# A change to a kernel

A Trainium2 kernel in Tile for eight cores. Each change is traced through the code before it is run; then its result is given, and at the end why.

## The inputs

From the reference program:

~~~python
kernel_name = 'mk_prb_d1_jaxref_r8_678f8f'
_drawn_inputs = setup_float32
def setup_float32(seed: int=0):
    np.random.seed(seed)
    _w = jnp.asarray
    def _L0_attn_setup():
        import jax, jax.numpy as jnp
        import numpy as np
        B, T, H = (4, 512, 256)
        G_EPS = 0.5
        LN_EPS = 1e-05
        INIT_STD = 0.02
        def _g_log(x):
            return jnp.where(x >= 0, jnp.log(jax.nn.relu(x) + G_EPS), -jax.nn.softplus(-x))
        key = jax.random.key(0)
        ks = jax.random.split(key, 4)
        return {'hidden_states': jax.random.normal(ks[0], (B, T, H), jnp.float32), 'W_z': jax.random.normal(ks[1], (H, H), jnp.float32) * INIT_STD, 'b_z': jnp.zeros((H,), jnp.float32), 'W_h': jax.random.normal(ks[2], (H, H), jnp.float32) * INIT_STD, 'b_h': jnp.zeros((H,), jnp.float32), 'ln_w': jnp.ones((H,), jnp.float32), 'ln_b': jnp.zeros((H,), jnp.float32), 'h0': jax.random.normal(ks[3], (H,), jnp.float32) * INIT_STD}
    _L0_attn_in = _L0_attn_setup()
    def _L0_ffn_setup():
        import jax, jax.numpy as jnp
        import numpy as np
        NUM_EXPERTS = 8
        TOP_K = 2
        HIDDEN = 256
        FFN = 704
        BATCH, SEQ = (2, 128)
        key = jax.random.key(0)
        ks = jax.random.split(key, 5)
        scale = 0.02
        hidden_states = jax.random.normal(ks[0], (BATCH, SEQ, HIDDEN), dtype=jnp.float32)
        w_gate = jax.random.normal(ks[1], (NUM_EXPERTS, HIDDEN), dtype=jnp.float32) * scale
        w1 = jax.random.normal(ks[2], (NUM_EXPERTS, FFN, HIDDEN), dtype=jnp.float32) * scale
        w2 = jax.random.normal(ks[3], (NUM_EXPERTS, HIDDEN, FFN), dtype=jnp.float32) * scale
        w3 = jax.random.normal(ks[4], (NUM_EXPERTS, FFN, HIDDEN), dtype=jnp.float32) * scale
        return {'hidden_states': hidden_states, 'w_gate': w_gate, 'w1': w1, 'w2': w2, 'w3': w3}
    _L0_ffn_in = _L0_ffn_setup()
    _d = {'L0_attn_hidden_states': _L0_attn_in['hidden_states'], 'L0_attn_W_z': _L0_attn_in['W_z'], 'L0_attn_b_z': _L0_attn_in['b_z'], 'L0_attn_W_h': _L0_attn_in['W_h'], 'L0_attn_b_h': _L0_attn_in['b_h'], 'L0_attn_ln_w': _L0_attn_in['ln_w'], 'L0_attn_ln_b': _L0_attn_in['ln_b'], 'L0_attn_h0': _L0_attn_in['h0'], 'L0_ffn_w_gate': _L0_ffn_in['w_gate'], 'L0_ffn_w1': _L0_ffn_in['w1'], 'L0_ffn_w2': _L0_ffn_in['w2'], 'L0_ffn_w3': _L0_ffn_in['w3']}
    _x0 = _d['L0_attn_hidden_states']
    _d['L0_attn_hidden_states'] = jax.random.normal(jax.random.fold_in(jax.random.key(0), 1), (2, 1024, 256), dtype=_x0.dtype)
    del _x0
    return _d
def setup_float32(seed=0):
    import zlib
    import numpy as np
    out = dict(_drawn_inputs(seed))
    spreads = {'L0_attn_b_z': (0.0, 1.18),
     'L0_attn_b_h': (0.0, 0.939),
     'L0_attn_ln_w': (1.0, 0.2),
     'L0_attn_ln_b': (0.0, 0.389)}
    factors = {'L0_attn_h0': 64.0,
     'L0_ffn_w_gate': 6.286,
     'L0_ffn_w1': 5.52,
     'L0_ffn_w2': 5.451,
     'L0_ffn_w3': 5.452,
     'L0_attn_W_h': 6.592}
    for name, (base, spread) in spreads.items():
        noise = np.random.default_rng([zlib.crc32(name.encode()), seed]).standard_normal(out[name].shape)
        drawn = base * np.exp(spread * noise) if base else spread * noise
        out[name] = jnp.asarray(drawn.astype(out[name].dtype))
    for name, factor in factors.items():
        out[name] = (out[name] * factor).astype(out[name].dtype)
    return out
def setup_inputs():
    return {k: jnp.asarray(v).astype(jnp.bfloat16) for k, v in setup_float32(0).items()}
~~~

## The kernel

This version passes the check below.

~~~python
import numpy as np
import concourse.bass as bass
from concourse import mybir
from concourse.replica_groups import PhysicalAddress, get_dma_mask_from_physical, logical_to_physical_core_id
from contextlib import ExitStack
G = [list(range(8))]
C = 96
NTOT = 2 * 1025 * 256
UNB = (NTOT / (NTOT - 1)) ** 0.5
BF = mybir.dt.bfloat16
F32 = mybir.dt.float32
F32R = mybir.dt.float32r
U32 = mybir.dt.uint32
A = mybir.AluOpType
AF = mybir.ActivationFunctionType
AX = mybir.AxisListType
ET = mybir.EngineType
ENGS = mybir.ALL_ENGINES
LNEXP = "natural_log_exp_and_others"
SILU = "silu_and_others"
def input_shard_spec():
    return {"L0_attn_hidden_states": (("core_a",), ("core_b", "hbm"), None)}
def kernel(tc, ins, outs):
    nc = tc.nc
    V, S, PE, GP, SY = nc.vector, nc.scalar, nc.tensor, nc.gpsimd, nc.sync
    x = ins["L0_attn_hidden_states"]
    out = outs[0]
    with ExitStack() as ctx:
        wk = ctx.enter_context(tc.sbuf_pool(name="wk", bufs=1))
        gp = ctx.enter_context(tc.sbuf_pool(name="gp", bufs=4))
        gc = ctx.enter_context(tc.sbuf_pool(name="gc", bufs=6))
        ps_l = ctx.enter_context(tc.psum_pool(name="ps_l", bufs=1))
        ps_b = ctx.enter_context(tc.psum_pool(name="ps_b", bufs=7))
        ctx.enter_context(tc.manual_schedule())
        def T(shape, dt, name):
            return wk.tile(shape, dt, name=name)
        def pb(shape, dt=F32):
            return ps_b.tile(shape, dt, name="pb")
        xt = T([128, 2, 256], BF, "xt")
        S.dma_start(out=xt[:], in_=x[0].rearrange("(n p) d -> p n d", p=128))
        S.preload_act_table_set(LNEXP)
        pid = SY.partition_id()
        w1, w2, w3 = ins["L0_ffn_w1"], ins["L0_ffn_w2"], ins["L0_ffn_w3"]
        mine = lambda w: w[bass.ds(pid, 1), :, :].rearrange("a r c -> (a r) c")
        wa = T([128, 2, 2, 704], BF, "wa")
        wb = T([128, 6, 256], BF, "wb")
        SY.dma_start_transpose(out=wa[:, :, 0, :], in_=mine(w3))
        SY.dma_start_transpose(out=wa[:, :, 1, :], in_=mine(w1))
        SY.dma_start_transpose(out=wb[:, 0:5, :], in_=mine(w2)[:, 0:640])
        w2r = T([128, 2, 64], BF, "w2r")
        SY.dma_start(out=w2r[:], in_=mine(w2)[:, 640:704].rearrange("(h p) f -> p h f", p=128))
        wg = T([128, 256], BF, "wg")
        brow = T([128, 2, 256], BF, "brow")
        epsc = T([128, 1], F32, "epsc")
        onesb = T([128, 256], BF, "onesb")
        V.memset(onesb[:], 1.0)
        V.memset(wg[:], 0.0)
        V.memset(brow[:], 0.0)
        V.memset(epsc[:], 1e-5)
        negb = T([128, 256], BF, "negb")
        V.memset(negb[:], -1.0)
        finf = [T([128, 8, 128], F32, f"fin{n}") for n in range(2)]
        fin = [f[:].bitcast(BF) for f in finf]
        V.memset(finf[0][:], 0.0)
        S.dma_start(out=wg[0:8, :], in_=ins["L0_ffn_w_gate"][:, :])
        wz = T([128, 2, 256], BF, "wz")
        wh = T([128, 2, 256], BF, "wh")
        S.dma_start(out=wz[:], in_=ins["L0_attn_W_z"][:, :].rearrange("(h p) d -> p h d", p=128))
        S.dma_start(out=brow[0:1, 0, :], in_=ins["L0_attn_b_z"][:].unsqueeze(0))
        S.dma_start(out=wh[:], in_=ins["L0_attn_W_h"][:, :].rearrange("(h p) d -> p h d", p=128))
        S.dma_start(out=brow[0:1, 1, :], in_=ins["L0_attn_b_h"][:].unsqueeze(0))
        h0 = T([128, 2], BF, "h0")
        SY.dma_start(out=h0[:], in_=ins["L0_attn_h0"][:].rearrange("(h p) -> p h", p=128))
        tab = np.full((8, 9), -1e30, np.float32)
        tab[:, 8] = 0.0
        for r in range(8):
            for q in range(8):
                if q // 4 == r // 4 and q < r:
                    tab[r, q] = 0.0
        table = nc.inline_tensor(tab, name="carry_mask")
        cmask = T([128, 9], F32, "cmask")
        SY.dma_start(out=cmask[:], in_=table[bass.ds(pid, 1), :].to_broadcast([128, 9]))
        lnw = T([128, 256], BF, "lnw")
        lnb = T([128, 256], BF, "lnb")
        SY.dma_start(out=lnw[:], in_=ins["L0_attn_ln_w"][:].unsqueeze(0).to_broadcast([128, 256]))
        SY.dma_start(out=lnb[:], in_=ins["L0_attn_ln_b"][:].unsqueeze(0).to_broadcast([128, 256]))
        onesf = T([128, 256], F32, "onesf")
        onesr = T([128, 128], F32R, "onesr")
        identr = T([128, 128], F32R, "identr")
        onesn = T([128, 128], F32, "onesn")
        ident = T([128, 128], BF, "ident")
        identf = T([128, 128], F32, "identf")
        triSf = T([128, 128], F32R, "triSf")
        triS = T([128, 128], BF, "triS")
        iot = T([128, C, 8], BF, "iot")
        iota8 = T([128, 8], F32, "iota8")
        GP.affine_select(out=ident[:], in_=onesb[:, 0:128], pattern=[[-1, 128]], compare_op=A.is_equal, fill=0.0, base=0, channel_multiplier=1)
        GP.affine_select(out=triS[:], in_=onesb[:, 0:128], pattern=[[1, 128]], compare_op=A.is_gt, fill=0.0, base=0, channel_multiplier=-1)
        GP.iota(out=iota8[:], pattern=[[1, 8]], base=0, channel_multiplier=0, allow_small_or_imprecise_dtypes=True)
        GP.iota(out=iot[:], pattern=[[1, C], [0, 8]], base=1, channel_multiplier=0, allow_small_or_imprecise_dtypes=True)
        GP.memset(onesf[:], 1.0)
        GP.affine_select(out=triSf[:], in_=onesb[:, 0:128], pattern=[[1, 128]], compare_op=A.is_gt, fill=0.0, base=0, channel_multiplier=-1)
        GP.tensor_copy(identf[:], ident[:])
        GP.tensor_copy(identr[:], ident[:])
        GP.tensor_copy(onesr[:], onesb[:, 0:128])
        GP.memset(onesn[:], 512 / NTOT)
        ntri = T([128, 256], F32R, "ntri")
        gt = T([128, 6, 2, 4 * C], BF, "gt")
        mhalf = T([128, 1], F32, "mhalf")
        GP.memset(mhalf[:], -0.5)
        zero = T([128, 256], F32, "zero")
        GP.memset(zero[:], 0.0)
        GP.memset(gt[0:64, 5], 0.0)
        GP.memset(wb[0:64, 5, :], 0.0)
        def warm(k):
            p = pb([128, 256])
            for _ in range(k):
                PE.matmul(p[:], lhsT=onesb[:, 0:128], rhs=onesb[:], start=True, stop=True)
        warm(10)
        st = T([128, 2, 6], F32, "st")
        mv = T([128, 2, 2], F32, "mv")
        for n in range(2):
            V.bn_stats(out=st[:, n, :], in_=xt[:, n, :])
        for n in range(2):
            V.bn_aggr(out=mv[:, n, :], in_=st[:, n, :])
        rstd = T([128, 2], F32, "rstd")
        pxT = pb([128, 2, 256], BF)
        for n in range(2):
            for dk in range(2):
                PE.transpose(pxT[:, dk, n * 128 : (n + 1) * 128], xt[:, n, dk * 128 : (dk + 1) * 128], ident[:])
        xT = T([128, 2, 256], BF, "xT")
        V.tensor_copy(xT[:], pxT[:])
        S.activation(rstd[:], mv[:, :, 1], AF.Ln, bias=epsc[:])
        S.activation(rstd[:], rstd[:], AF.Exp, scale=-0.5)
        pg_ = pb([128, 2, 128], BF)
        for dk in range(2):
            PE.transpose(pg_[:, dk, :], wg[:, dk * 128 : (dk + 1) * 128], ident[:])
        warm(2)
        wgT = T([128, 2, 8], BF, "wgT")
        V.tensor_copy(wgT[:], pg_[:, :, 0:8])
        lg = pb([128, 3, 8])
        for dk in range(2):
            PE.matmul(lg[:, 2, :], lhsT=onesb[:, 0:128], rhs=wgT[:, dk, :], start=dk == 0, stop=dk == 1)
        for n in range(2):
            for dk in range(2):
                PE.matmul(lg[:, n, :], lhsT=xT[:, dk, n * 128 : (n + 1) * 128], rhs=wgT[:, dk, :], start=dk == 0, stop=dk == 1)
        gs = T([128, 8], F32, "gs")
        xn = T([128, 2, 256], BF, "xn")
        for n in range(2):
            V.tensor_scalar(out=xn[:, n, :], in0=xt[:, n, :], scalar1=mv[:, n, 0:1], scalar2=rstd[:, n : n + 1], op0=A.subtract, op1=A.mult)
        V.tensor_copy(gs[:], lg[:, 2, :])
        def transpose4(src, name):
            p = pb([128, 2, 256], BF)
            for h in range(2):
                for dk in range(2):
                    PE.transpose(p[:, dk, h * 128 : (h + 1) * 128], src[:, h, dk * 128 : (dk + 1) * 128], ident[:])
            t = T([128, 2, 256], BF, name)
            S.copy(t[:], p[:])
            return t
        wzT = transpose4(wz, "wzT")
        warm(1)
        kz = pb([128, 2, 256])
        kh = pb([128, 2, 256])
        pxt = pb([128, 2, 256], BF)
        for n in range(2):
            for dk in range(2):
                PE.transpose(pxt[:, dk, n * 128 : (n + 1) * 128], xn[:, n, dk * 128 : (dk + 1) * 128], ident[:])
        xnT = T([128, 2, 256], BF, "xnT")
        S.copy(xnT[:], pxt[:])
        whT = transpose4(wh, "whT")
        lo_ = T([128, 2, 8], F32, "logits")
        t8 = T([128, 2, 8], F32, "t8")
        ix = T([128, 2, 8], U32, "ix")
        ixf = T([128, 2, 2], F32, "ixf")
        m0 = T([128, 2, 8], F32, "m0")
        m1 = T([128, 2, 8], F32, "m1")
        mask = T([128, 2, 8], BF, "mask")
        dl = T([128, 2, 8], F32, "dl")
        for n in range(2):
            V.scalar_tensor_tensor(out=lo_[:, n, :], in0=gs[:], scalar=mv[:, n, 0:1], in1=lg[:, n, :], op0=A.mult, op1=A.subtract, reverse1=True)
        for n in range(2):
            V.max(out=t8[:, n, :], in_=lo_[:, n, :])
        for n in range(2):
            V.max_index(out=ix[:, n, :], in_max=t8[:, n, :], in_values=lo_[:, n, :])
        V.tensor_copy(ixf[:], ix[:, :, 0:2])
        i8b = iota8[:].unsqueeze(1).to_broadcast([128, 2, 8])
        V.tensor_tensor(out=m0[:], in0=i8b, in1=ixf[:, :, 0:1].to_broadcast([128, 2, 8]), op=A.is_equal)
        V.tensor_tensor(out=m1[:], in0=i8b, in1=ixf[:, :, 1:2].to_broadcast([128, 2, 8]), op=A.is_equal)
        V.tensor_tensor(out=mask[:], in0=m0[:], in1=m1[:], op=A.add)
        for n in range(2):
            V.tensor_scalar(out=dl[:, n, :], in0=lo_[:, n, :], scalar1=t8[:, n, 0:1], scalar2=rstd[:, n : n + 1], op0=A.subtract, op1=A.mult)
        ex = T([128, 2, 8], F32, "ex")
        exm = T([128, 2, 8], F32, "exm")
        den = T([128, 2], F32, "den")
        rden = T([128, 2], F32, "rden")
        wt = T([128, 2, 8], BF, "wt")
        def proj(k, wT, i, hs=(0, 1)):
            for h in hs:
                for dk in range(2):
                    PE.matmul(k[:, h, :], lhsT=wT[:, dk, h * 128 : (h + 1) * 128], rhs=xnT[:, dk, :], start=h == 0 and dk == 0, stop=False, skip_group_check=True)
                PE.matmul(k[:, h, :], lhsT=brow[:, i, h * 128 : (h + 1) * 128], rhs=onesb[:], start=False, stop=True, skip_group_check=True)
        proj(kz, wzT, 0)
        pos = pb([128, 3, 8])
        PE.matmul(pos[:, 0, :], lhsT=triS[:], rhs=mask[:, 0, :], start=True, stop=True)
        PE.matmul(pos[:, 1, :], lhsT=onesb[:, 0:128], rhs=mask[:, 0, :], start=True, stop=False)
        PE.matmul(pos[:, 1, :], lhsT=triS[:], rhs=mask[:, 1, :], start=False, stop=True)
        pm = T([128, 2, 8], BF, "pm")
        V.scalar_tensor_tensor(out=pm[:], in0=pos[:, 0:2, :], scalar=1.0, in1=mask[:], op0=A.add, op1=A.mult)
        for n in range(2):
            PE.matmul(pos[:, 2, :], lhsT=onesb[:, 0:128], rhs=mask[:, n, :], start=n == 0, stop=n == 1)
        proj(kh, whT, 1)
        Bx = pb([128, 2, 256])
        proj(Bx, wzT, 0)
        kzf = kz[:].rearrange("p h t -> p (h t)")
        khf = kh[:].rearrange("p h t -> p (h t)")
        P = T([128, 2, C, 8], BF, "P")
        def onehot(n):
            V.tensor_tensor(out=P[:, n, :, :], in0=iot[:], in1=pm[:, n, :].unsqueeze(1).to_broadcast([128, C, 8]), op=A.is_equal)
        onehot(0)
        cmax = T([128, 1], F32, "cmax")
        flag = T([128, 1], mybir.dt.int32, "flag")
        wov = T([128, 8, 2], F32, "wov")
        V.tensor_reduce(out=cmax[:], in_=pos[:, 2, :], axis=AX.X, op=A.max)
        onehot(1)
        wr = T([128, 2, 128], BF, "wr")
        xnf = T([128, 2, 256], F32, "xnf")
        for n in range(2):
            GP.tensor_scalar(out=xnf[:, n, :], in0=xt[:, n, :], scalar1=mv[:, n, 0:1], scalar2=rstd[:, n : n + 1], op0=A.subtract, op1=A.mult)
        for wi in range(2):
            GP.tensor_copy(wr[:, :, wi * 64 : wi * 64 + 64], wa[:, :, wi, 640:704])
        GP.affine_select(out=ntri[:], in_=negb[:], pattern=[[1, 256]], compare_op=A.is_ge, fill=0.0, base=0, channel_multiplier=-1)
        GP.memset(finf[1][:], 0.0)
        xres = T([128, 2, 256], F32R, "xres")
        GP.tensor_copy(xres[:], xt[:])
        l = T([128, 512], F32, "l")
        xm = T([128, 512], F32, "xm")
        rl = T([128, 512], F32, "rl")
        l2 = T([128, 512], F32, "l2")
        sp = T([128, 2, 256], F32R, "sp")
        S.activation(l[:], kzf, AF.Abs)
        S.activation(ex[:], dl[:], AF.Exp)
        S.activation(l[:], l[:], AF.Exp, scale=-1.0)
        S.activation(l[:], l[:], AF.Ln, bias=1.0)
        V.tensor_tensor(out=exm[:], in0=ex[:], in1=mask[:], op=A.mult)
        V.tensor_scalar(out=xm[:], in0=khf, scalar1=0.0, scalar2=None, op0=A.min)
        V.tensor_scalar(out=rl[:], in0=khf, scalar1=0.0, scalar2=None, op0=A.max)
        S.activation(l2[:], xm[:], AF.Exp)
        for h in range(2):
            S.activation(rl[:, h * 256 : h * 256 + 256], rl[:, h * 256 : h * 256 + 256], AF.Ln, bias=1.0, scale=2.0)
            S.activation(l2[:, h * 256 : h * 256 + 256], l2[:, h * 256 : h * 256 + 256], AF.Ln, bias=1.0)
        V.tensor_reduce(out=den[:], in_=exm[:], axis=AX.X, op=A.add)
        for h in range(2):
            V.scalar_tensor_tensor(out=sp[:, h, :], in0=kz[:, h, :], scalar=0.0, in1=l[:, h * 256 : h * 256 + 256], op0=A.max, op1=A.add)
        V.reciprocal(rden[:], den[:])
        V.tensor_scalar(out=flag[:], in0=cmax[:], scalar1=C + 0.5, scalar2=None, op0=A.is_gt)
        V.tensor_tensor(out=wt[:], in0=exm[:], in1=rden[:].unsqueeze(2).to_broadcast([128, 2, 8]), op=A.mult)
        xg = T([128, 8, 2, C], BF, "xg")
        rx = T([128, 8, 2, C], BF, "rx")
        pgs = {}
        pgb = {}
        for n in range(2):
            for c in range(2):
                for dk in range(2):
                    if n == 0:
                        pgb[c, dk] = pb([128, 512])
                        pgs[c, dk] = pgb[c, dk][:, 0 : 4 * C].rearrange("p (s e) -> p s e", e=8)
                    PE.matmul(pgs[c, dk], lhsT=xn[:, n, dk * 128 : (dk + 1) * 128], rhs=P[:, n, c * (C // 2) : (c + 1) * (C // 2), :], start=n == 0, stop=n == 1)
        PE.matmul(Bx[:, 0, :], lhsT=triSf[:], rhs=sp[:, 0, :], start=False, stop=True, skip_group_check=True)
        PE.matmul(Bx[:, 1, :], lhsT=onesr[:], rhs=sp[:, 0, :], start=False, stop=False, skip_group_check=True)
        PE.matmul(Bx[:, 1, :], lhsT=triSf[:], rhs=sp[:, 1, :], start=False, stop=True, skip_group_check=True)
        for c in range(2):
            for dk in range(2):
                (S.copy if c == 1 else V.tensor_copy)(xg[:, :, dk, c * (C // 2) : (c + 1) * (C // 2)].rearrange("p e s -> p s e"), pgs[c, dk])
        wtx = T([128, 2, 16, 8], BF, "wtx")
        S.copy(wtx[:], wt[:].unsqueeze(2).to_broadcast([128, 2, 16, 8]))
        gv = T([128, 512], F32, "gv")
        with tc.collective(replica_groups=G, shared_outs=[rx[:]], sems=1) as cc:
            GP.tensor_tensor(out=gv[:, 0:256], in0=rl[:, 0:256], in1=xm[:, 0:256], op=A.add)
            GP.tensor_tensor(out=gv[:, 0:256], in0=gv[:, 0:256], in1=l2[:, 0:256], op=A.subtract)
            GP.tensor_tensor(out=gv[:, 256:512], in0=rl[:, 256:512], in1=xm[:, 256:512], op=A.add)
            i = cc.remote_dma_broadcast_einops(rx[:], xg[:], remote_sem=cc.sems[0], rearrange="R p S k f -> S p R k f")
            cc.wait_inc(cc.sems[0], i, acquire=[rx[:]])
        V.scalar_tensor_tensor(out=wov[:].rearrange("p e n -> p n e"), in0=pm[:], scalar=C + 0.5, in1=wt[:], op0=A.is_gt, op1=A.mult)
        g0 = T([128, 4, 2], F32, "g0")
        V.tensor_scalar(out=g0[:, 0, :], in0=h0[:], scalar1=0.0, scalar2=None, op0=A.min)
        V.tensor_scalar(out=g0[:, 1, :], in0=h0[:], scalar1=0.0, scalar2=None, op0=A.max)
        S.activation(g0[:, 2, :], g0[:, 0, :], AF.Exp)
        S.activation(g0[:, 2, :], g0[:, 2, :], AF.Ln, bias=1.0)
        S.activation(g0[:, 1, :], g0[:, 1, :], AF.Ln, bias=1.0, scale=2.0)
        PT = T([128, 2, 7, 128], BF, "PT")
        def weigh(n):
            GP.tensor_tensor(out=PT[:, n, 0:6, :], in0=PT[:, n, 0:6, :], in1=PT[:, n, 6, :].unsqueeze(1).to_broadcast([128, 6, 128]), op=A.mult)
        def ptrans(n, bank):
            p = bank.bitcast(BF)[:, 0:896].rearrange("p (k t) -> p k t", k=7)
            for k in range(6):
                PE.transpose(p[:, k, :], P[:, n, 16 * k : 16 * k + 16, :].rearrange("p s e -> p (s e)"), ident[:])
            PE.transpose(p[:, 6, :], wtx[:, n, :, :].rearrange("p s e -> p (s e)"), ident[:])
            return p
        pw2 = pb([64, 256], BF)
        for h in range(2):
            PE.transpose(pw2[:, h * 128 : (h + 1) * 128], w2r[:, h, :], ident[:])
        S.copy(wb[64:128, 5, :], pw2[:])
        pts = [ptrans(0, pb([128, 512])[:]), ptrans(1, pgb[0, 0][:])]
        S.copy(PT[:, 0], pts[0])
        M = T([128, 2, 257], F32, "M")
        V.memset(M[:, :, 0:1], -1e30)
        dd = T([128, 2, 2, 256], F32, "dd")
        Ss = T([128, 2, 256], F32, "Ss")
        lnS = T([128, 2, 256], F32R, "lnS")
        ag = T([128, 9, 2, 2], F32, "ag")
        le = T([128, 2, 2], F32, "le")
        V.memset(ag[:, 8, :, 1], 1.0)
        GP.tensor_tensor(out=g0[:, 0, :], in0=g0[:, 0, :], in1=g0[:, 2, :], op=A.subtract)
        GP.tensor_tensor(out=g0[:, 0, :], in0=g0[:, 0, :], in1=g0[:, 1, :], op=A.add)
        GP.tensor_copy(ag[:, 8, :, 0], g0[:, 0, :])
        u = T([128, 2, 256], F32, "u")
        V.tensor_tensor(out=u[:, 0, :], in0=Bx[:, 0, :], in1=gv[:, 0:256], op=A.add)
        fn = {k: T([128, 6, 256], BF, f"fn{k}") for k in (1, 3)}
        fn2 = T([128, 2, 704], BF, "fn2")
        fT = T([128, 6, 6, 128], BF, "fT")
        fs = T([128, 2, 256], BF, "fs")
        fg = T([128, 6, 256], BF, "fg")
        fy = T([128, 256], F32, "fy")
        wsh = T([128, 7, 2], F32, "wsh")
        lhT = ps_l.tile([128, 2, 256], F32, name="lhT")
        lhf = lhT[:].rearrange("p n f -> p (n f)")
        pu = lhT
        p = lhf.bitcast(BF)[:, 0:768].rearrange("p (k f) -> p k f", k=6)
        ovf = nc.values_load(flag[0:1, 0:1], engines=ENGS, min_val=0, max_val=1)
        with tc.If(ovf > 0):
            S.preload_act_table_set(SILU)
            with tc.For_i(0, 8, 1) as e:
                for k, w in ((1, w1), (3, w3)):
                    SY.dma_start(out=fn[k][:, 0:5, :], in_=w[bass.ds(e, 1), 0:640, :].rearrange("a (j p) d -> p (a j) d", p=128))
                    SY.dma_start(out=fn[k][0:64, 5, :], in_=w[bass.ds(e, 1), 640:704, :].rearrange("a p d -> p (a d)"))
                SY.dma_start(out=fn2[:], in_=w2[bass.ds(e, 1), :, :].rearrange("a (h p) f -> p (a h) f", p=128))
                for j in range(6):
                    z = 128 if j < 5 else 64
                    f = slice(j * 128, j * 128 + z)
                    for h in range(2):
                        PE.transpose(p[:, h, 0:z], fn[1][0:z, j, h * 128 : (h + 1) * 128], ident[0:z, 0:z])
                        PE.transpose(p[:, 2 + h, 0:z], fn[3][0:z, j, h * 128 : (h + 1) * 128], ident[0:z, 0:z])
                        PE.transpose(p[0:z, 4 + h, :], fn2[:, h, f], ident[:])
                    if j < 5:
                        S.copy(fT[:, j], p)
                    else:
                        S.copy(fT[:, j, 0:4, 0:z], p[:, 0:4, 0:z])
                        S.copy(fT[0:z, j, 4:6, :], p[0:z, 4:6, :])
                    for k in range(2):
                        for dk in range(2):
                            PE.matmul(pu[0:z, k, :], lhsT=fT[:, j, 2 * k + dk, 0:z], rhs=xnT[:, dk, :], start=k == 0 and dk == 0, stop=dk == 1, skip_group_check=True)
                    S.activation(fs[0:z, 0, :], pu[0:z, 0, :], AF.Silu)
                    S.copy(fs[0:z, 1, :], pu[0:z, 1, :])
                    GP.tensor_tensor(out=fg[0:z, j, :], in0=fs[0:z, 0, :], in1=fs[0:z, 1, :], op=A.mult)
                for n in range(2):
                    for j in range(6):
                        z = 128 if j < 5 else 64
                        PE.matmul(pu[:, n, :], lhsT=fg[0:z, j, n * 128 : (n + 1) * 128], rhs=fT[0:z, j, 4:6, :], start=j == 0, stop=j == 5)
                    S.activation(fy[:], pu[:, n, :], AF.Copy, scale=wov[:, 0, n : n + 1])
                    GP.tensor_tensor(out=xres[:, n, :], in0=fy[:], in1=xres[:, n, :], op=A.add)
                GP.tensor_copy(wsh[:], wov[:, 1:8, :])
                GP.tensor_copy(wov[:, 0:7, :], wsh[:])
            S.preload_act_table_set(LNEXP)
        S.copy(PT[:, 1], pts[1])
        for n in range(2):
            PE.matmul(lhT[:, n, :], lhsT=sp[:, 0, n * 128 : (n + 1) * 128], rhs=ntri[:], start=n == 0, stop=False, skip_group_check=True)
            PE.matmul(lhT[:, n, 128:256], lhsT=sp[:, 1, n * 128 : (n + 1) * 128], rhs=ntri[:, 0:128], start=False, stop=False, skip_group_check=True)
        for h in range(2):
            if h == 1:
                V.tensor_tensor(out=u[:, 1, :], in0=Bx[:, 1, :], in1=gv[:, 256:512], op=A.add)
                V.tensor_tensor(out=u[:, 1, :], in0=u[:, 1, :], in1=l2[:, 256:512], op=A.subtract)
            V.tensor_tensor_scan(out=M[:, h, 1:257], data0=u[:, h, :], data1=u[:, h, :], initial=-1e30, op0=A.max, op1=A.max)
            GP.tensor_tensor(out=dd[:, h, 0, :], in0=M[:, h, 0:256], in1=M[:, h, 1:257], op=A.subtract)
        for h in range(2):
            V.tensor_tensor(out=dd[:, h, 1, :], in0=u[:, h, :], in1=M[:, h, 1:257], op=A.subtract)
        sg = T([128, 9, 2], F32, "sg")
        sq0 = T([128, 2], F32, "sq0")
        ys = T([128, 6, 256], BF, "ys")
        def g1o(g, j, k1, k3=None):
            o = 64 if j == 5 else 0
            p1 = K[k1][o:128, 0 : 4 * C]
            p3 = K[k3][:, 0 : 4 * C] if j < 5 else K[k1][0:64, 0 : 4 * C]
            return p1, p3, o, g, j
        def g1q(g, j, p, k):
            pp = K[k][:, 0 : 4 * C]
            for dk in range(2):
                w = wa[:, dk, 1 - p, j * 128 : (j + 1) * 128] if j < 5 else wr[:, dk, :]
                PE.matmul(pp, lhsT=w, rhs=rx[:, :, dk, 48 * g : 48 * g + 48].rearrange("p r (k s) -> p k r s", s=16), start=dk == 0, stop=dk == 1)
        def g1s(p1, p3, o, g, j):
            s1 = gp.tile([128, 4 * C], BF, name="s1")
            S.activation(s1[o:128], p1, AF.Silu)
            return s1, p3, o, g, j
        def g1m(s1, p3, o, g, j):
            V.tensor_tensor(out=gt[o:128, j, g, :], in0=s1[o:128], in1=p3, op=A.mult)
        def g1v(*a):
            g1m(*g1s(*a))
        def g1d(p1, p3, o, g, j, eng=V.tensor_copy):
            c3 = gc.tile([128, 4 * C], BF, name="c3")
            eng(c3[o:128], p3)
            return p1, c3[o:128], o, g, j
        def g2q(k0, k1):
            return [K[k0][:, 0:256], K[k1][:, 0:256], K[k1][:, 256:512]]
        def g2c(q, g, cs, first=(), last=False, ts=(0, 1, 2)):
            for c in cs:
                for t in ts:
                    PE.matmul(q[t], lhsT=gt[:, c, g, t * 128 : (t + 1) * 128], rhs=wb[:, c, :], start=t in first and c == cs[0], stop=last and c == cs[-1], skip_group_check=True)
        def alltoall(g):
            with tc.collective(replica_groups=G, shared_outs=[ry[:, 3 * g : 3 * g + 3, :]], sems=1) as cc:
                i = cc.remote_dma_broadcast_einops(ry[:, 3 * g : 3 * g + 3, :], ys[:, 3 * g : 3 * g + 3, :], remote_sem=cc.sems[0], rearrange="R (S a) k f -> S (a R) k f")
                cc.wait_inc(cc.sems[0], i, acquire=[ry[:, 3 * g : 3 * g + 3, :]])
        ry = T([128, 6, 256], BF, "ry")
        K = [pb([128, 512]) for k in range(7)]
        K = K[2:5] + [K[5], K[0], K[6], K[1]]
        for j in range(3):
            g1q(0, j, 1, j)
        for j in range(3):
            g1q(0, j, 0, 3 + j)
        g1q(0, 5, 0, 6)
        a = {j: g1o(0, j, 3 + j, j) for j in range(3)}
        a[5] = g1o(0, 5, 6)
        a[3], a[4] = g1o(0, 3, 0, 1), g1o(0, 4, 2, 3)
        for j in range(2):
            a[j] = g1d(*a[j], eng=S.copy)
        a[2] = g1d(*a[2])
        g1q(0, 3, 0, 0)
        g1q(0, 3, 1, 1)
        g1q(0, 4, 0, 2)
        for h in range(2):
            S.activation(dd[:, h, :, :], dd[:, h, :, :], AF.Exp)
        S.preload_act_table_set(SILU)
        weigh(0)
        for h in range(2):
            V.tensor_tensor_scan(out=Ss[:, h, :], data0=dd[:, h, 0, :], data1=dd[:, h, 1, :], initial=0.0, op0=A.mult, op1=A.add)
            if h == 0:
                V.tensor_copy(le[:, :, 0], M[:, :, 256])
        V.tensor_copy(le[:, :, 1], Ss[:, :, 255])
        with tc.collective(replica_groups=G, shared_outs=[ag[:, 0:8]], sems=1) as cc:
            i = cc.remote_dma_broadcast_einops(ag[:, 0:8], le[:], remote_sem=cc.sems[0], repeat="R p h f -> S p R h f")
            cc.wait_inc(cc.sems[0], i, acquire=[ag[:, 0:8]])
        V.tensor_reduce(out=sg[:, 8, 0:1], in_=g0[:, 0, :], axis=AX.X, op=A.add)
        V.tensor_tensor(out=sq0[:], in0=g0[:, 0, :], in1=g0[:, 0, :], op=A.mult)
        V.tensor_reduce(out=sg[:, 8, 1:2], in_=sq0[:], axis=AX.X, op=A.add)
        V.tensor_scalar(out=sg[:, 8, 0:1], in0=sg[:, 8, 0:1], scalar1=2.0 / 512, scalar2=None, op0=A.mult)
        V.tensor_scalar(out=sg[:, 8, 1:2], in0=sg[:, 8, 1:2], scalar1=2.0 / 512, scalar2=None, op0=A.mult)
        weigh(1)
        for j in range(3):
            g1v(*a[j])
        g1q(0, 4, 1, 3)
        cM = T([128, 2, 9], F32, "cM")
        mc = T([128, 2], F32, "mc")
        Sc = T([128, 2], F32, "Sc")
        Mn = T([128, 2, 256], F32R, "Mn")
        ea = T([128, 2, 256], F32, "ea")
        eb = T([128, 2, 256], F32, "eb")
        V.tensor_tensor(out=cM[:], in0=ag[:, :, :, 0].rearrange("p r h -> p h r"), in1=cmask[:].unsqueeze(1).to_broadcast([128, 2, 9]), op=A.add)
        V.tensor_reduce(out=mc[:], in_=cM[:], axis=AX.X, op=A.max)
        V.tensor_tensor(out=cM[:], in0=cM[:], in1=mc[:].unsqueeze(2).to_broadcast([128, 2, 9]), op=A.subtract)
        for h in range(2):
            V.tensor_scalar(out=Mn[:, h, :], in0=M[:, h, 1:257], scalar1=mc[:, h : h + 1], scalar2=None, op0=A.max)
            GP.tensor_tensor(out=ea[:, h, :], in0=M[:, h, 1:257], in1=Mn[:, h, :], op=A.subtract)
        for j in (5, 3, 4):
            g1v(*a[j])
        q = g2q(5, 4)
        g2c(q, 0, (0, 1, 2), first=(0, 1))
        g1q(1, 0, 1, 0)
        g1q(1, 0, 0, 2)
        g2c(q, 0, (5, 3))
        S.preload_act_table_set(LNEXP)
        sl = T([128, 2], F32, "sl")
        S.activation(cM[:], cM[:], AF.Exp)
        V.tensor_tensor(out=cM[:], in0=cM[:], in1=ag[:, :, :, 1].rearrange("p r h -> p h r"), op=A.mult)
        for h in range(2):
            S.activation(ea[:, h, :], ea[:, h, :], AF.Exp)
            S.activation(eb[:, h, :], Mn[:, h, :], AF.Exp, scale=-1.0, bias=mc[:, h : h + 1])
            (GP if h else V).tensor_tensor(out=Ss[:, h, :], in0=Ss[:, h, :], in1=ea[:, h, :], op=A.mult)
        V.tensor_reduce(out=Sc[:], in_=cM[:], axis=AX.X, op=A.add)
        for h in range(2):
            V.scalar_tensor_tensor(out=Ss[:, h, :], in0=eb[:, h, :], scalar=Sc[:, h : h + 1], in1=Ss[:, h, :], op0=A.mult, op1=A.add)
        g2c(q, 0, (4,), last=True)
        for h in range(2):
            for n in range(2):
                PE.matmul(lhT[:, n, h * 128 : (h + 1) * 128], lhsT=Mn[:, h, n * 128 : (n + 1) * 128], rhs=identr[:], start=False, stop=False, skip_group_check=True)
        g1q(1, 1, 1, 6)
        g1q(1, 1, 0, 1)
        for h in range(2):
            S.activation(lnS[:, h, :], Ss[:, h, :], AF.Ln)
            for n in range(2):
                PE.matmul(lhT[:, n, h * 128 : (h + 1) * 128], lhsT=lnS[:, h, n * 128 : (n + 1) * 128], rhs=identr[:], start=False, stop=True, skip_group_check=True)
            if h == 0:
                g1q(1, 5, 0, 3)
                S.copy(ys[:, 1:3, :], K[4][:].rearrange("p (t d) -> p t d", t=2))
            else:
                S.copy(ys[:, 0, :], q[0])
        g1q(1, 2, 1, 4)
        g1q(1, 2, 0, 5)
        S.preload_act_table_set(SILU)
        b = {0: g1o(1, 0, 2, 0), 1: g1o(1, 1, 1, 6), 5: g1o(1, 5, 3), 2: g1o(1, 2, 5, 4), 3: g1o(1, 3, 0, 6), 4: g1o(1, 4, 4, 6)}
        for j in (0, 1):
            b[j] = g1d(*b[j])
        st0 = T([128, 6], F32, "st0")
        V.bn_stats(out=st0[:], in_=lhf)
        V.bn_aggr(out=sl[:], in_=st0[:])
        V.scalar_tensor_tensor(out=sl[:, 1:2], in0=sl[:, 0:1], scalar=sl[:, 0:1], in1=sl[:, 1:2], op0=A.mult, op1=A.add)
        for j in (2, 5):
            b[j] = g1d(*b[j])
        g1q(1, 3, 0, 0)
        g1q(1, 3, 1, 6)
        b[3] = g1d(*b[3])
        g1q(1, 4, 0, 4)
        g1q(1, 4, 1, 6)
        b[4] = g1d(*b[4])
        with tc.collective(replica_groups=G, shared_outs=[sg[:, 0:8, :]], sems=1) as cc:
            i = cc.remote_dma_broadcast_einops(sg[:, 0:8, :], sl[:], remote_sem=cc.sems[0], repeat="R p f -> S p R f")
            cc.wait_inc(cc.sems[0], i, acquire=[sg[:, 0:8, :]])
        alltoall(0)
        q = [K[k][:, 0:256] for k in (2, 1, 3)]
        for j in (0, 1, 5, 2, 3, 4):
            g1v(*b[j])
        S.preload_act_table_set(LNEXP)
        g2c(q, 1, (0,), first=(0, 1), ts=(0, 1))
        g2c(q, 1, (1,), ts=(0, 1))
        g2c(q, 1, (0,), first=(2,), ts=(2,))
        g2c(q, 1, (1,), ts=(2,))
        g2c(q, 1, (5, 2))
        pst = K[5][:, 0:18]
        PE.matmul(pst, lhsT=onesn[:], rhs=sg[:].rearrange("p r f -> p (r f)"), start=True, stop=True)
        g2c(q, 1, (3, 4), last=True)
        mm = T([128, 2], F32, "mm")
        vv = T([128, 2], F32, "vv")
        V.tensor_reduce(out=mm[:], in_=pst.rearrange("p (r f) -> p f r", f=2), axis=AX.X, op=A.add)
        V.scalar_tensor_tensor(out=vv[:, 0:1], in0=mm[:, 0:1], scalar=mm[:, 0:1], in1=mm[:, 1:2], op0=A.mult, op1=A.subtract, reverse1=True)
        V.tensor_scalar(out=vv[:, 0:1], in0=vv[:, 0:1], scalar1=UNB * UNB, scalar2=None, op0=A.mult)
        GP.tensor_tensor(out=vv[:, 0:1], in0=vv[:, 0:1], in1=mhalf[:], op=A.pow)
        V.scalar_tensor_tensor(out=vv[:, 1:2], in0=mm[:, 0:1], scalar=-1.0, in1=vv[:, 0:1], op0=A.mult, op1=A.mult)
        hs = T([128, 2, 256], F32, "hs")
        st2 = T([128, 2, 6], F32, "st2")
        mv2 = T([128, 2, 2], F32, "mv2")
        rs2 = T([128, 2], F32, "rs2")
        for n in range(2):
            S.activation(hs[:, n, :], lhT[:, n, :], AF.Exp, bias=vv[:, 1:2], scale=vv[:, 0:1])
            if n == 0:
                S.copy(ys[:, 5, :], q[2])
        V.tensor_copy(ys[:, 3, :], q[0])
        V.tensor_copy(ys[:, 4, :], q[1])
        pf = [K[k][:, 0:256] for k in (5, 4)]
        for n in range(2):
            PE.matmul(pf[n], lhsT=identr[:], rhs=xres[:, n, :], start=True, stop=False)
            PE.matmul(pf[n], lhsT=ident[:], rhs=lnb[:], start=False, stop=False)
            for k in range(3):
                PE.matmul(pf[n], lhsT=PT[:, n, k, :], rhs=ry[:, k, :], start=False, stop=False)
        alltoall(1)
        ob = T([128, 2, 256], BF, "ob")
        for n in range(2):
            (GP if n else V).tensor_tensor(out=hs[:, n, :], in0=hs[:, n, :], in1=xnf[:, n, :], op=A.add)
        for n in range(2):
            V.bn_stats(out=st2[:, n, :], in_=hs[:, n, :])
            V.bn_aggr(out=mv2[:, n, :], in_=st2[:, n, :])
            S.activation(rs2[:, n : n + 1], mv2[:, n, 1:2], AF.Ln, bias=epsc[:])
            S.activation(rs2[:, n : n + 1], rs2[:, n : n + 1], AF.Exp, scale=-0.5)
        def nrm(n):
            V.scalar_tensor_tensor(out=hs[:, n, :], in0=hs[:, n, :], scalar=mv2[:, n, 0:1], in1=lnw[:], op0=A.subtract, op1=A.mult)
        nrm(0)
        for m in range(2):
            for k in range(3, 6):
                PE.matmul(pf[m], lhsT=PT[:, m, k, :], rhs=ry[:, k, :], start=False, stop=k == 5)
        for m in range(2):
            V.scalar_tensor_tensor(out=ob[:, m, :], in0=hs[:, m, :], scalar=rs2[:, m : m + 1], in1=pf[m], op0=A.mult, op1=A.add)
            if m == 0:
                nrm(1)
        ov = out[:, :, :].rearrange("b t d -> (b t) d").rearrange("(r n p) d -> p r n d", n=2, p=128)
        with tc.collective(replica_groups=G, shared_outs=fin, sems=2) as cc:
            for arm in tc.SwitchCoreId([ET.Pool]):
                first = arm.logical - arm.logical % 8
                phys = [logical_to_physical_core_id(first + r, arm.node_id_4) for r in range(8)]
                masks = [get_dma_mask_from_physical(p, phys[0]) for p in phys]
                rank = arm.logical % 8
                if rank == 0:
                    cc.wait_entry_barrier(synchronizes=fin)
                    for n in range(2):
                        cc.wait_inc(cc.sems[n], sum(m.bit_count() for m in masks[1:]), acquire=[fin[n]])
                else:
                    pa = PhysicalAddress.from_phys(phys[0], node_id=arm.node_id_4)
                    for n in range(2):
                        cc.remote_dma(fin[n][:, rank, :], ob[:, n, :], remote_sem=cc.sems[n], pid=pa.pnc, routing_id=pa.rid, dma_engine_mask=masks[rank])
        for n in range(2):
            SY.dma_start(out=ov[:, 0, n, :], in_=ob[:, n, :])
        for k in range(4):
            n, w = k // 2, slice((k % 2) * 64, (k % 2) * 64 + 64)
            (S if k % 2 else SY).dma_start(out=ov[w, 1:8, n, :], in_=fin[n][w, 1:8, :])
~~~

## The check

Each version is built for the chip and then run in the instruction-level simulator with its race detector on. The run must end, and the outputs must be finite and agree with the reference within bounds. A version can fail by a data race, a semaphore race, a deadlock, NaN or inf, wrong values, a read of memory that it has not written, or a refusal by the build. The simulator fills memory that was never written with NaN and refuses most reads of bytes that still belong to an earlier tile. Tile gives a tile its slot at its first write; tiles of one tag take their slots in the order in which the code first writes them, while other ready work may be reordered; a deadlock over slots is found when the kernel is built.

## Change 1, to the kernel above

~~~diff
--- before.py
+++ after.py
@@ -27,7 +27,7 @@
     out = outs[0]
     with ExitStack() as ctx:
         wk = ctx.enter_context(tc.sbuf_pool(name="wk", bufs=1))
-        gp = ctx.enter_context(tc.sbuf_pool(name="gp", bufs=4))
+        gp = ctx.enter_context(tc.sbuf_pool(name="gp", bufs=6))
         gc = ctx.enter_context(tc.sbuf_pool(name="gc", bufs=6))
         ps_l = ctx.enter_context(tc.psum_pool(name="ps_l", bufs=1))
         ps_b = ctx.enter_context(tc.psum_pool(name="ps_b", bufs=7))
@@ -87,7 +87,7 @@
         onesf = T([128, 256], F32, "onesf")
         onesr = T([128, 128], F32R, "onesr")
         identr = T([128, 128], F32R, "identr")
-        onesn = T([128, 128], F32, "onesn")
+        onesn = T([128, 2, 128], F32, "onesn")
         ident = T([128, 128], BF, "ident")
         identf = T([128, 128], F32, "identf")
         triSf = T([128, 128], F32R, "triSf")
@@ -103,7 +103,8 @@
         GP.tensor_copy(identf[:], ident[:])
         GP.tensor_copy(identr[:], ident[:])
         GP.tensor_copy(onesr[:], onesb[:, 0:128])
-        GP.memset(onesn[:], 512 / NTOT)
+        for i in range(2):
+            GP.memset(onesn[:, i, :], 512 / NTOT * UNB ** (i + 1))
         ntri = T([128, 256], F32R, "ntri")
         gt = T([128, 6, 2, 4 * C], BF, "gt")
         mhalf = T([128, 1], F32, "mhalf")
@@ -290,18 +291,16 @@
         PT = T([128, 2, 7, 128], BF, "PT")
         def weigh(n):
             GP.tensor_tensor(out=PT[:, n, 0:6, :], in0=PT[:, n, 0:6, :], in1=PT[:, n, 6, :].unsqueeze(1).to_broadcast([128, 6, 128]), op=A.mult)
-        def ptrans(n, bank):
-            p = bank.bitcast(BF)[:, 0:896].rearrange("p (k t) -> p k t", k=7)
-            for k in range(6):
-                PE.transpose(p[:, k, :], P[:, n, 16 * k : 16 * k + 16, :].rearrange("p s e -> p (s e)"), ident[:])
-            PE.transpose(p[:, 6, :], wtx[:, n, :, :].rearrange("p s e -> p (s e)"), ident[:])
-            return p
         pw2 = pb([64, 256], BF)
         for h in range(2):
             PE.transpose(pw2[:, h * 128 : (h + 1) * 128], w2r[:, h, :], ident[:])
         S.copy(wb[64:128, 5, :], pw2[:])
-        pts = [ptrans(0, pb([128, 512])[:]), ptrans(1, pgb[0, 0][:])]
-        S.copy(PT[:, 0], pts[0])
+        pts = [b[:].bitcast(BF)[:, 0:896].rearrange("p (k t) -> p k t", k=7) for b in (pb([128, 512]), pgb[0, 0])]
+        for n in range(2):
+            for k in range(6):
+                PE.transpose(pts[n][:, k, :], P[:, n, 16 * k : 16 * k + 16, :].rearrange("p s e -> p (s e)"), ident[:])
+        for n in range(2):
+            PE.transpose(pts[n][:, 6, :], wtx[:, n, :, :].rearrange("p s e -> p (s e)"), ident[:])
         M = T([128, 2, 257], F32, "M")
         V.memset(M[:, :, 0:1], -1e30)
         dd = T([128, 2, 2, 256], F32, "dd")
@@ -361,7 +360,8 @@
                 GP.tensor_copy(wsh[:], wov[:, 1:8, :])
                 GP.tensor_copy(wov[:, 0:7, :], wsh[:])
             S.preload_act_table_set(LNEXP)
-        S.copy(PT[:, 1], pts[1])
+        for n in range(2):
+            S.copy(PT[:, n], pts[n])
         for n in range(2):
             PE.matmul(lhT[:, n, :], lhsT=sp[:, 0, n * 128 : (n + 1) * 128], rhs=ntri[:], start=n == 0, stop=False, skip_group_check=True)
             PE.matmul(lhT[:, n, 128:256], lhsT=sp[:, 1, n * 128 : (n + 1) * 128], rhs=ntri[:, 0:128], start=False, stop=False, skip_group_check=True)
@@ -471,8 +471,9 @@
         V.tensor_tensor(out=cM[:], in0=cM[:], in1=ag[:, :, :, 1].rearrange("p r h -> p h r"), op=A.mult)
         for h in range(2):
             S.activation(ea[:, h, :], ea[:, h, :], AF.Exp)
+            (GP if h else V).tensor_tensor(out=Ss[:, h, :], in0=Ss[:, h, :], in1=ea[:, h, :], op=A.mult)
+        for h in range(2):
             S.activation(eb[:, h, :], Mn[:, h, :], AF.Exp, scale=-1.0, bias=mc[:, h : h + 1])
-            (GP if h else V).tensor_tensor(out=Ss[:, h, :], in0=Ss[:, h, :], in1=ea[:, h, :], op=A.mult)
         V.tensor_reduce(out=Sc[:], in_=cM[:], axis=AX.X, op=A.add)
         for h in range(2):
             V.scalar_tensor_tensor(out=Ss[:, h, :], in0=eb[:, h, :], scalar=Sc[:, h : h + 1], in1=Ss[:, h, :], op0=A.mult, op1=A.add)
@@ -488,50 +489,48 @@
                 PE.matmul(lhT[:, n, h * 128 : (h + 1) * 128], lhsT=lnS[:, h, n * 128 : (n + 1) * 128], rhs=identr[:], start=False, stop=True, skip_group_check=True)
             if h == 0:
                 g1q(1, 5, 0, 3)
-                S.copy(ys[:, 1:3, :], K[4][:].rearrange("p (t d) -> p t d", t=2))
-            else:
-                S.copy(ys[:, 0, :], q[0])
+        S.copy(ys[:, 1:3, :], K[4][:].rearrange("p (t d) -> p t d", t=2))
+        V.tensor_copy(ys[:, 0, :], q[0])
         g1q(1, 2, 1, 4)
         g1q(1, 2, 0, 5)
         S.preload_act_table_set(SILU)
-        b = {0: g1o(1, 0, 2, 0), 1: g1o(1, 1, 1, 6), 5: g1o(1, 5, 3), 2: g1o(1, 2, 5, 4), 3: g1o(1, 3, 0, 6), 4: g1o(1, 4, 4, 6)}
+        b = {0: g1o(1, 0, 2, 0), 1: g1o(1, 1, 1, 6), 5: g1o(1, 5, 3), 2: g1o(1, 2, 5, 4), 3: g1o(1, 3, 0, 6), 4: g1o(1, 4, 4, 2)}
         for j in (0, 1):
             b[j] = g1d(*b[j])
         st0 = T([128, 6], F32, "st0")
         V.bn_stats(out=st0[:], in_=lhf)
+        b[2] = g1d(*b[2])
         V.bn_aggr(out=sl[:], in_=st0[:])
         V.scalar_tensor_tensor(out=sl[:, 1:2], in0=sl[:, 0:1], scalar=sl[:, 0:1], in1=sl[:, 1:2], op0=A.mult, op1=A.add)
-        for j in (2, 5):
-            b[j] = g1d(*b[j])
         g1q(1, 3, 0, 0)
         g1q(1, 3, 1, 6)
-        b[3] = g1d(*b[3])
         g1q(1, 4, 0, 4)
-        g1q(1, 4, 1, 6)
-        b[4] = g1d(*b[4])
         with tc.collective(replica_groups=G, shared_outs=[sg[:, 0:8, :]], sems=1) as cc:
             i = cc.remote_dma_broadcast_einops(sg[:, 0:8, :], sl[:], remote_sem=cc.sems[0], repeat="R p f -> S p R f")
             cc.wait_inc(cc.sems[0], i, acquire=[sg[:, 0:8, :]])
         alltoall(0)
-        q = [K[k][:, 0:256] for k in (2, 1, 3)]
-        for j in (0, 1, 5, 2, 3, 4):
+        q = [K[1][:, 0:256], K[1][:, 256:512], K[3][:, 0:256]]
+        b[0] = g1s(*b[0])
+        g1q(1, 4, 1, 2)
+        g1m(*b[0])
+        for j in (1, 5, 2, 3, 4):
             g1v(*b[j])
         S.preload_act_table_set(LNEXP)
-        g2c(q, 1, (0,), first=(0, 1), ts=(0, 1))
+        g2c(q, 1, (0,), first=(0,), ts=(0, 1))
         g2c(q, 1, (1,), ts=(0, 1))
         g2c(q, 1, (0,), first=(2,), ts=(2,))
         g2c(q, 1, (1,), ts=(2,))
         g2c(q, 1, (5, 2))
         pst = K[5][:, 0:18]
-        PE.matmul(pst, lhsT=onesn[:], rhs=sg[:].rearrange("p r f -> p (r f)"), start=True, stop=True)
+        for i in range(2):
+            PE.matmul(pst[:, 9 * i : 9 * i + 9], lhsT=onesn[:, i, :], rhs=sg[:, :, i], start=i == 0, stop=i == 1, skip_group_check=True)
         g2c(q, 1, (3, 4), last=True)
         mm = T([128, 2], F32, "mm")
         vv = T([128, 2], F32, "vv")
-        V.tensor_reduce(out=mm[:], in_=pst.rearrange("p (r f) -> p f r", f=2), axis=AX.X, op=A.add)
+        V.tensor_reduce(out=mm[:], in_=pst.rearrange("p (f r) -> p f r", f=2), axis=AX.X, op=A.add)
         V.scalar_tensor_tensor(out=vv[:, 0:1], in0=mm[:, 0:1], scalar=mm[:, 0:1], in1=mm[:, 1:2], op0=A.mult, op1=A.subtract, reverse1=True)
-        V.tensor_scalar(out=vv[:, 0:1], in0=vv[:, 0:1], scalar1=UNB * UNB, scalar2=None, op0=A.mult)
         GP.tensor_tensor(out=vv[:, 0:1], in0=vv[:, 0:1], in1=mhalf[:], op=A.pow)
-        V.scalar_tensor_tensor(out=vv[:, 1:2], in0=mm[:, 0:1], scalar=-1.0, in1=vv[:, 0:1], op0=A.mult, op1=A.mult)
+        V.scalar_tensor_tensor(out=vv[:, 1:2], in0=mm[:, 0:1], scalar=-1.0 / UNB, in1=vv[:, 0:1], op0=A.mult, op1=A.mult)
         hs = T([128, 2, 256], F32, "hs")
         st2 = T([128, 2, 6], F32, "st2")
         mv2 = T([128, 2, 2], F32, "mv2")
@@ -540,8 +539,7 @@
             S.activation(hs[:, n, :], lhT[:, n, :], AF.Exp, bias=vv[:, 1:2], scale=vv[:, 0:1])
             if n == 0:
                 S.copy(ys[:, 5, :], q[2])
-        V.tensor_copy(ys[:, 3, :], q[0])
-        V.tensor_copy(ys[:, 4, :], q[1])
+        V.tensor_copy(ys[:, 3:5, :], K[1][:].rearrange("p (t d) -> p t d", t=2))
         pf = [K[k][:, 0:256] for k in (5, 4)]
         for n in range(2):
             PE.matmul(pf[n], lhsT=identr[:], rhs=xres[:, n, :], start=True, stop=False)
~~~

### Trace

1. The hunks, in order.
 - Pool `gp`: 4 to 6 buffers (`s1`, 768 bytes each).
 - `onesn`: [128, 128] to [128, 2, 128] F32, filled with two constants by `GP.memset`.
 - `ptrans` is inlined. `pts` holds views of a fresh `pb` bank and of `pgb[0, 0]`; the `wtx` transposes come last, and `S.copy(PT[:, 0], ...)` leaves this place.
 - Both `PT` copies now stand after the `If`.
 - The `Ss *= ea` products are issued before the `eb` exponentials.
 - The `ys` 0:3 copies leave the h loop; `ys[:, 0]` moves from S to V.
 - Group 1 of the FFN: `b[4]` takes p3 from K[2]; `b[5]`, `b[3]`, `b[4]` lose their `c3` copies; `g1q(1, 4, 1, 2)` comes after `g1s(b[0])`; `q` becomes two halves of K[1] plus K[3]; `first=(0,)`.
 - `pst` is written by two matmuls of nine columns, the reduce is regrouped, and the UNB scaling moves.
 - `ys[:, 3:5]` is copied from K[1] in one instruction.

2. Space. Growth is 2 × 768 + 512 = 2048 bytes per partition. The largest tiles (`gt` 9216, `fT` 9216, `finf` 8192, `wa` 5632, the 2 KiB work tiles and the rest) come to roughly 150 KiB, far below the 208 KiB usable. Closed.

3. `pts`. Can the moved copy starve the `pb` slots? The seven K tiles are first written in `g1q(0, ...)`, from K[0] to K[6]. Earlier holders are `Bx`, the `pgb` banks, `pw2` and the `pts[0]` bank. The last reader of `Bx` is `u[:, 1, :] = Bx[:, 1, :] + gv`, and of the `pts` banks `S.copy(PT[:, n], pts[n])`. Both are issued before the first `g1q`. No `pb` tile is first written between `pts` and K, and the `If` body uses only `lhT` in PSUM. The S copies wait only on earlier PE transposes, so no cycle forms.

4. Is `pts[1]` written before `pgb[0, 0]` is drained? Its reader is `V.tensor_copy` of `xg` for c = 0, dk = 0, issued before and tracked on the tile. Each bank takes 7 × 128 = 896 bf16 out of 1024. Interleaving the transposes is harmless: a 2-byte transpose overwrites and never accumulates. The comprehension's `b` is local to it. `weigh(0)` reads `PT[:, 0]` after the moved copy. Closed.

5. `Ss`, `ea`, `eb`. The product needs `ea[:, h]` after Exp and the scanned `Ss`; the final `scalar_tensor_tensor` needs `eb`, `Sc` and the product. All writers remain before their readers in code order. Closed.

6. `ys` and its banks. `q = g2q(5, 4)` gives q0 = K[5][0:256], q1 and q2 = the halves of K[4]. `g2c(q, 0, (4,), last=True)` finishes them. `S.copy(ys[:, 1:3, :], K[4])` and `V.tensor_copy(ys[:, 0, :], q[0])` are issued before `g1q(1, 2, 1, 4)` and `g1q(1, 2, 0, 5)` overwrite those banks, and before `alltoall(0)`. PE waits for S at K[4] and for V at K[5]; S waits only for its Ln inputs and earlier matmuls, and V's copy for earlier matmuls. No cycle.

7. Group 1 bank by bank. After the prelude: K[0] = w3 j0, K[2] = w1 j0, K[6] = w3 j1, K[1] = w1 j1, K[3] = j5 both, K[4] = w3 j2, K[5] = w1 j2.
 - `b[0]`: c3 from K[0]. `b[1]`: c3 from K[6]. `b[2]`: c3 from K[4].
 - `g1q(1, 3, 0, 0)`: K[0] free after the first copy. `g1q(1, 3, 1, 6)`: K[6] free after the second. `g1q(1, 4, 0, 4)`: K[4] free after the third.
 - `b[3]` = (K[0], K[6]) matches w1, w3 of j3.
 - `b[4]` = (K[4], K[2]). Is K[2] still wanted by `b[0]`? `b[0] = g1s(*b[0])` reads it through Silu, then `g1q(1, 4, 1, 2)` writes it, and `g1m(*b[0])` uses only `s1` and `c3`. Right values.
 - The p argument 1 selects `wa[:, dk, 0]`, which holds w3; the p3 side is right.

8. `b[5]` without `c3`: the product has in0 `s1[64:128]` in SBUF and in1 `K[3][0:64]` in PSUM. Is the partition difference legal? Only one input is PSUM, as the Trainium skill's PSUM page requires, and the hang described for VectorE needs two SBUF inputs in different quadrants. `a[5]` has exactly this form, with K[6], in the kernel that builds. `b[3]` and `b[4]` use full partitions with one PSUM input each. Closed.

9. Pools. `gc` takes three tiles in group 0 and three in group 1: six. `gp` takes six `s1` tiles per group with six slots; each group-0 tile is consumed by its `g1m` before its slot is needed. The extra split of `g1s` and `g1m` keeps one `s1` live across a matmul that does not touch `gp`. Closed.

10. Second product, q = K[1][0:256], K[1][256:512], K[3][0:256]. For c = 0, t = 0: `start=True` clears the bits of the whole K[1] bank and writes 0:256. Then t = 1 with `start=False`: are the old bits of columns 256:384 a danger? They were cleared one instruction earlier on all four quadrants, as M = 128, so the matmul overwrites 256:512. c = 1, 5, 2, 3, 4 then add. K[3] starts once with t = 2 in its own bank. The old contents were read by the Silu of `b[1]` (K[1]) and by both reads of `b[5]` (K[3]), issued earlier. With `first=(0, 1)` the half-0 bits would have been lost; the change made it `(0,)`. Correct.

11. `pst` in K[5]. `b[2]`'s Silu has read K[5]. i = 0 clears the bank and writes columns 0:9; i = 1, without start, finds bits clear at 9:18 and overwrites. Is the missing stop on columns 0:9 harmful? The PSUM page states that `last_mm` has no observable effect, and a synchronised read in mid-group is allowed; `skip_group_check=True` is on both. `rhs=sg[:, :, i]` is [128, 9] at a step of two elements, fp32 with fp32. The output starts at byte 36, a multiple of 4.

12. Arithmetic. Columns are now f-major, matched by `"p (f r) -> p f r"`. mm0' = UNB·m and mm1' = UNB²·s, so mm1' − mm0'² = UNB²(s − m²), the former value. The bias is −(1/UNB)·UNB·m·v = −m·v. `onesn[:, i]` uses `UNB ** (i + 1)`: UNB, then UNB². Both halves are filled before use. `pf[0]` restarts K[5] after the reduce of `pst`. Closed.

13. Tail. `ys[:, 3:5]` takes all 512 columns of K[1], both halves finished by `last=True`; `ys[:, 5]` takes K[3]. Both precede `alltoall(1)`. `pf[1]` on K[4] follows the Silu of `b[4]`. PE waits at `g1q(1, 4, 1, 2)` for a Silu whose input is long complete, so no cycle enters there.

14. Weighing. No fault was found. The riskiest new access is the unstarted matmul into K[1][256:512], closed by the t = 0 `start=True` directly before it; next is K[2]'s reuse, closed by `b[0] = g1s(*b[0])`. What remains is a possible builder objection to the unstopped first half of `pst`. The forecast is a pass.

Verdict before the run: it passes the check (chance of passing: 88 in 100).

### Result

The version passed the check.

## Why change 1 passed

A near version was refused by the build:

~~~text
AssertionError: tensor_scalar on nc.gpsimd: op0=mult and op1=pow must each be one of bypass, add, subtract, mult, max, min, is_equal, is_gt, is_ge, is_le, is_lt, the Pool engine's TENSOR_SCALAR op set (neuron-cc: NCC_IXCG966 "Instruction engine check failed (Pool)"; a bit-vector op pair is a Vector-engine-only form there, NCC_IBIR766). not_equal and the bit-vector ops run on nc.vector.tensor_scalar; divide, pow, mod and abs_max on neither engine's tensor_scalar
~~~

From that version to this one:

~~~diff
--- before.py
+++ after.py
@@ -88,5 +88,5 @@
         onesr = T([128, 128], F32R, "onesr")
         identr = T([128, 128], F32R, "identr")
-        onesn = T([128, 128], F32, "onesn")
+        onesn = T([128, 2, 128], F32, "onesn")
         ident = T([128, 128], BF, "ident")
         identf = T([128, 128], F32, "identf")
@@ -104,5 +104,6 @@
         GP.tensor_copy(identr[:], ident[:])
         GP.tensor_copy(onesr[:], onesb[:, 0:128])
-        GP.memset(onesn[:], 512 / NTOT)
+        for i in range(2):
+            GP.memset(onesn[:, i, :], 512 / NTOT * UNB ** (i + 1))
         ntri = T([128, 256], F32R, "ntri")
         gt = T([128, 6, 2, 4 * C], BF, "gt")
@@ -522,12 +523,13 @@
         g2c(q, 1, (5, 2))
         pst = K[5][:, 0:18]
-        PE.matmul(pst, lhsT=onesn[:], rhs=sg[:].rearrange("p r f -> p (r f)"), start=True, stop=True)
+        for i in range(2):
+            PE.matmul(pst[:, 9 * i : 9 * i + 9], lhsT=onesn[:, i, :], rhs=sg[:, :, i], start=i == 0, stop=i == 1, skip_group_check=True)
         g2c(q, 1, (3, 4), last=True)
         mm = T([128, 2], F32, "mm")
         vv = T([128, 2], F32, "vv")
-        V.tensor_reduce(out=mm[:], in_=pst.rearrange("p (r f) -> p f r", f=2), axis=AX.X, op=A.add)
+        V.tensor_reduce(out=mm[:], in_=pst.rearrange("p (f r) -> p f r", f=2), axis=AX.X, op=A.add)
         V.scalar_tensor_tensor(out=vv[:, 0:1], in0=mm[:, 0:1], scalar=mm[:, 0:1], in1=mm[:, 1:2], op0=A.mult, op1=A.subtract, reverse1=True)
-        GP.tensor_scalar(out=vv[:, 0:1], in0=vv[:, 0:1], scalar1=UNB * UNB, scalar2=-0.5, op0=A.mult, op1=A.pow)
-        V.scalar_tensor_tensor(out=vv[:, 1:2], in0=mm[:, 0:1], scalar=-1.0, in1=vv[:, 0:1], op0=A.mult, op1=A.mult)
+        GP.tensor_tensor(out=vv[:, 0:1], in0=vv[:, 0:1], in1=mhalf[:], op=A.pow)
+        V.scalar_tensor_tensor(out=vv[:, 1:2], in0=mm[:, 0:1], scalar=-1.0 / UNB, in1=vv[:, 0:1], op0=A.mult, op1=A.mult)
         hs = T([128, 2, 256], F32, "hs")
         st2 = T([128, 2, 6], F32, "st2")
~~~

The version holds because the power stays on `GP.tensor_tensor(..., in1=mhalf[:], op=A.pow)`. The near version instead ran `GP.tensor_scalar(... op0=A.mult, op1=A.pow)`, and the build refused exactly that pair. The rule comes from the message: `pow` is outside Pool's tensor_scalar set, and neither engine's tensor_scalar takes it. That diff also routes the UNB² factor another way. `onesn[:, i, :]` carries `UNB ** (i + 1)`, so the mean sum is scaled by UNB and the second-moment sum by UNB². Then `mm[:, 1:2]` minus the square of `mm[:, 0:1]` is UNB² times the variance, with no separate scaling instruction before the power, and `-1.0 / UNB` removes the extra UNB from the bias.

That needs two matmuls in K[5]. `start=i == 0` clears the whole bank's written-bits once. The second matmul has no start: it finds the bits of columns 9:18 clear, overwrites those columns and leaves 0:9 alone.

The same rule, from the PSUM page, guards the place most easily broken: both halves of K[1] now accumulate as separate groups. `first=(0,)` lets only t = 0 start there. A start on t = 1 would clear the bits of t = 0, and its next matmul would overwrite its partial sum (not run). K[2] is refilled only after `b[0] = g1s(*b[0])` has read it.

On a chip. No chip run of this version is shown, and a pass in the simulator leaves that open.

The trace in hindsight. The forecast was right. Steps 10 to 12 decided it: one start per bank in K[1] and K[5], and the UNB algebra; their numbers recount correctly. One figure is off: step 2 says the tiles "come to roughly 150 KiB"; adding the printed tiles and both pools gives about 135 KiB, and growth is 1536 + 512 = 2048 bytes as stated, so the closing stands. Step 8 is sound: the page's rules on PSUM inputs and on two SBUF inputs do not forbid the form, and `a[5]` shows that the build and the simulator accept it. The run settles step 14's open doubt for build and simulator: the unstopped first half of `pst` is accepted with `skip_group_check=True`. The trace did not test which instruction form may carry `pow`, the point on which the near version was refused.

To carry over. When folding a constant around a power on Pool, check that the instruction form accepts the op: here `pow` is accepted in `GP.tensor_tensor` and refused in tensor_scalar. When two accumulations are open at once in one PSUM bank and the same quadrants, check that no matmul after the first one issued there has start.
